# A change to a kernel

A Trainium2 kernel in raw Bass. Each change is traced through the code before it is run; then its result is given, and at the end why.

## The inputs

From the reference program:

~~~python
kernel_name = 'mk_perceiver_d4_seqx_r4_dc8f76'
~~~

The reference program's inputs, by name, type and shape:

~~~text
x: float32 [32, 64, 256]
ctx_1024: float32 [32, 256, 256]
mask_Bx1x1xS2_fk0: float32 [32, 1, 1, 256]
L0_xattn_Wq: float32 [256, 256]
L0_xattn_bq: float32 [256]
L0_xattn_Wk: float32 [256, 256]
L0_xattn_bk: float32 [256]
L0_xattn_Wv: float32 [256, 256]
L0_xattn_bv: float32 [256]
L0_xattn_Wo: float32 [256, 256]
L0_xattn_bo: float32 [256]
L0_attn_gamma: float32 [256]
L0_attn_beta: float32 [256]
L0_attn_Wqkv: float32 [256, 768]
L0_attn_Wout: float32 [256, 256]
L0_ffn_gW1: float32 [256, 256]
L0_ffn_gb1: float32 [256]
L0_ffn_gW2: float32 [8, 256]
L0_ffn_gb2: float32 [8]
L0_ffn_eW1: float32 [8, 1024, 256]
L0_ffn_eb1: float32 [8, 1024]
L0_ffn_eW2: float32 [8, 256, 1024]
L0_ffn_eb2: float32 [8, 256]
L1_xattn_ln_l_w: float32 [256]
L1_xattn_ln_l_b: float32 [256]
L1_xattn_ln_c_w: float32 [256]
L1_xattn_ln_c_b: float32 [256]
L1_xattn_Wq: float32 [256, 1024]
L1_xattn_Wkv: float32 [256, 2048]
L1_xattn_Wo: float32 [1024, 256]
L1_xattn_bo: float32 [256]
L1_attn_wq: float32 [256, 256]
L1_attn_wk: float32 [256, 256]
L1_attn_wv: float32 [256, 256]
L1_attn_wo: float32 [256, 256]
L1_attn_gn_w: float32 [256]
L1_attn_gn_b: float32 [256]
L1_ffn_Wg: float32 [256, 8]
L1_ffn_W_in: float32 [8, 256, 1024]
L1_ffn_W_out: float32 [8, 512, 256]
L2_attn_Wqkv: float32 [768, 256]
L2_attn_bqkv: float32 [768]
L2_attn_Wo: float32 [256, 256]
L2_attn_bo: float32 [256]
L2_attn_wq: float32 [16]
L2_attn_wk: float32 [16]
L2_ffn_tile_sigs: float32 [8, 32]
L2_ffn_W: float32 [8, 256, 256]
L2_ffn_b: float32 [8, 256]
L3_xattn_Wq: float32 [256, 256]
L3_xattn_bq: float32 [256]
L3_xattn_Wk: float32 [256, 256]
L3_xattn_bk: float32 [256]
L3_xattn_Wv: float32 [256, 256]
L3_xattn_bv: float32 [256]
L3_xattn_Wo: float32 [256, 256]
L3_xattn_bo: float32 [256]
L3_attn_W_zf: float32 [256, 128]
L3_attn_b_zf: float32 [128]
L3_attn_W_hf: float32 [256, 128]
L3_attn_b_hf: float32 [128]
L3_attn_W_zs: float32 [256, 128]
L3_attn_b_zs: float32 [128]
L3_attn_W_hs: float32 [256, 128]
L3_attn_b_hs: float32 [128]
L3_attn_W_g: float32 [256, 256]
L3_attn_b_g: float32 [256]
L3_ffn_w_gate: int32 [768, 256]
L3_ffn_w_up: int32 [768, 256]
L3_ffn_w_down: int32 [256, 768]
~~~

## The kernel

This version passes the check below. Parts that the changes do not touch are left out, as marked.

~~~python
import math
from contextlib import ExitStack, contextmanager
import concourse.bass as bass
from concourse import mybir
ALU = mybir.AluOpType
ACT = mybir.ActivationFunctionType
F32 = mybir.dt.float32
I32 = mybir.dt.int32
R32 = mybir.dt.float32r
AX_X = mybir.AxisListType.X
P = 128
BATCH = 32
SEQ = 64
DIM = 256
KC = DIM // P
TOKENS = BATCH * SEQ
TILES = TOKENS // P
NKEY = 256
# ... lines 19 to 34 left out
        def ps(name, shape, dt=F32):
            return ctx.enter_context(nc.psum_tensor(unique(name), shape, dt))
        def sem(name):
            s = nc.alloc_semaphore(unique(name))
            sems.append(s)
            return s
# ... lines 41 to 47 left out
    def __init__(self, eng, sem, base=0):
        self.eng, self.sem, self.base, self.n = eng, sem, base, 0
# ... lines 50 to 73 left out
        def sem(name):
            s = nc.alloc_semaphore(unique(name))
            sems.append(s)
            return s
# ... lines 78 to 88 left out
class CrossWeights:
    NCT = 4
    def __init__(self, sb, sem, d, ctxT, wkv=None, bk=None, bv=None, ctx=None, wo=None, bo=None):
        self.d, self.ctxT, self.ctx, self.wkv, self.bk, self.bv, self.wo, self.bo = d, ctxT, ctx, wkv, bk, bv, wo, bo
        self.OWN = wkv is not None
        self.CT = [sb("ca_ctxT", [P, KC, NKEY]) for _ in range(self.NCT)]
# ... lines 95 to 97 left out
        self.s_ct = [sem(f"ctx{u}_loaded") for u in range(self.NCT)]
# ... lines 99 to 112 left out
    def load_context(self, sp, b):
        u = b % self.NCT
        sp.dma_start(self.CT[u][:, :, :], self.ctxT[b // 2, b % 2].rearrange("(c p) s -> p c s", p=P)).then_inc(self.s_ct[u], 16)
# ... lines 116 to 136 left out
    def prepare(self, pool):
        for u in range(2):
            pool.memset(self.V[u][:, :, :, :, :], 0.0 if self.OWN else 1.0).then_inc(self.s_set, 1)
        if self.OWN:
# ... lines 141 to 144 left out
            for b in range(2):
                pool.wait_ge(self.s_ct[b], 16)
                pool.tensor_copy(self.CH[b][:, :, :], self.CT[b][:, :, :]).then_inc(self.s_ch, 1)
# ... lines 148 to 375 left out
class ExpertWeights:
    E, F = 8, 512
    CAP = -(-2 * TOKENS * 5 // (8 * 4))
    def __init__(self, nc, sb, sem, d):
# ... lines 380 to 392 left out
        self.s_wg, self.s_c, self.s_wi, self.s_wo = sem("wg_loaded"), sem("constants_loaded"), sem("win_loaded"), sem("wout_loaded")
# ... lines 394 to 399 left out
    def load(self, sp):
        d = self.d
        sp.dma_start(self.WG[:, :, :], rows_to_sbuf(d["L1_ffn_Wg"])).then_inc(self.s_wg, 16)
        sp.dma_start(self.OR[:, :], d["expert_order"]).then_inc(self.s_c, 16)
        sp.dma_start(self.BE[:, :], d["before"]).then_inc(self.s_c, 16)
        sp.dma_start(self.BASE[:, :], d["queue_starts"]).then_inc(self.s_c, 16)
        sp.dma_start(self.SPARE[:, :], d["spare_rows"]).then_inc(self.s_c, 16)
# ... lines 407 to 424 left out
    def __init__(self, sb, sem, X, XNT, ident, ST, twice=False, affine=None, residual=False):
        self.X, self.XNT, self.ident, self.ST = X, XNT, ident, ST
# ... lines 427 to 506 left out
def layernorm_transposed(nc, X, XNT, ident, ST, twice=False, affine=None, residual=False, rows=None, by_position=False, fresh=False,
                         loads=(), prepare=None, logits=None):
# ... lines 509 to 705 left out
def cross_attention(nc, X, ST, QT, ident, ones, held, norm, mask=None, loads=(), ahead=None):
# ... lines 707 to 709 left out
    GR, NR = KC, 4
# ... lines 711 to 719 left out
    with stage(nc) as (sb, ps, sem):
        NCT = held.NCT
        CT, V, S16, HALF = held.CT, held.V, held.S16, held.HALF
        KT = [sb("ca_kT", [P, KC, NKEY]) for _ in range(2)] if OWN else None
        QB = [sb("ca_q_spread", [P, GR, 2, SEQ]) for _ in range(2)]
        PR = [sb("ca_probs", [P, 8, NKEY]) for _ in range(2)]
        PT = [sb("ca_probsT", [P, 8, 2, P]) for _ in range(2)]
        nmax = [sb("ca_neg_max", [P, 8]) for _ in range(2)]
# ... lines 728 to 745 left out
        psS = ps("ca_scores", [P, NR, 512])
# ... lines 747 to 761 left out
        s_rb, s_ri, s_rt, s_o, s_at = sem("inv_sums_spread"), sem("inv_sums_ready"), sem("inv_sumsT_ready"), sem("attended"), sem("attendedT_ready")
        NW = 16 * (6 if OWN else 2)
        with nc.Block() as block:
            @block.sync
            def _(sp):
                def load(b):
                    if b >= NCT:
                        if OWN:
                            sp.wait_ge(s_cl, b - NCT + 1)
                        else:
                            sp.wait_ge(s_s, (b - NCT + 1) * 2)
# ... lines 773 to 788 left out
            def _(pool):
                def spread(b):
# ... lines 791 to 794 left out
                    nc.gpsimd.tensor_tensor(QB[b % 2][:, :, :, :], q, m, ALU.mult).then_inc(s_q, 1)
                def spread_inverse(b):
                    pool.wait_ge(s_ri, b + 1)
                    if b >= 2:
                        pool.wait_ge(s_o, b - 1)
# ... lines 800 to 829 left out
                for b in range(NB):
                    spread_inverse(b)
                    if b + 2 < NB:
# ... lines 833 to 835 left out
                        if not OWN:
                            pool.wait_ge(s_o, b + 1)
# ... lines 838 to 845 left out
            def _(pe):
# ... lines 847 to 865 left out
                def scores(b, ns):
# ... lines 867 to 869 left out
                    else:
                        pe.wait_ge(s_ct[b % NCT], 16 * (b // NCT + 1))
# ... lines 872 to 899 left out
                def attend(b):
# ... lines 901 to 922 left out
                    last.then_inc(s_o, 1)
# ... lines 924 to 971 left out
            def _(act):
                def exponentiate(b, n):
                    act.wait_ge(s_mx, 2 * b + n + 1)
                    for a in range(4):
                        p = 4 * n + a
                        last = nc.scalar.activation(PR[b % 2][:, p, :], psS[:, p // 2, (p % 2) * NKEY:(p % 2 + 1) * NKEY], ACT.Exp,
                                                    bias=nmax[b % 2][:, p:p + 1], accum_out=sums[b % 2][:, p:p + 1])
                    last.then_inc(s_e, 1)
                def turned(b, n):
                    u = 4 * b + 2 * n
                    act.wait_ge(s_t, u + 1)
                    nc.scalar.copy(PT[b % 2][:, 4 * n:4 * n + 2, :, :].rearrange("p a c q -> p (a c) q"), psT[u % len(psT)][:, :, :]).then_inc(s_ta, 1)
                def keys(b):
                    act.wait_ge(s_fill, PLACE[("K", b)] + 1)
                    for g in range(GR):
                        last = nc.scalar.activation(KT[b % 2][:, g, :], psA2[:, g, :], ACT.Identity, bias=BK[:, g:g + 1])
                    last.then_inc(s_empty, 1)
                def high(b):
                    act.wait_ge(s_ct[b % NCT], 16 * (b // NCT + 1))
                    if b >= NCT:
                        act.wait_ge(s_fill, PLACE[("V", b - NCT)] + 1)
                    nc.scalar.copy(CH[b % NCT][:, :, :], CT[b % NCT][:, :, :]).then_inc(s_ch, 1)
# ... lines 994 to 1001 left out
                for b in range(NB):
# ... lines 1003 to 1011 left out
                    if OWN and b + NCT < NB:
                        high(b + NCT)
            @block.vector
            def _(dve):
                def largest(b, n):
                    dve.wait_ge(s_s, 2 * b + n + 1)
                    nc.vector.tensor_reduce(nmax[b % 2][:, 4 * n:4 * n + 4], psS[:, 2 * n:2 * n + 2, :].rearrange("p r (g k) -> p r g k", g=GR),
                                            AX_X, ALU.max, negate=True).then_inc(s_mx, 1)
                def turned(b, n):
                    u = 4 * b + 2 * n + 1
                    dve.wait_ge(s_t, u + 1)
                    nc.vector.tensor_copy(PT[b % 2][:, 4 * n + 2:4 * n + 4, :, :].rearrange("p a c q -> p (a c) q"), psT[u % len(psT)][:, :, :]).then_inc(s_td, 1)
# ... lines 1024 to 1027 left out
                def low(b):
                    dve.wait_ge(s_ch, b + 1)
                    nc.vector.tensor_tensor(CL[b % NCT][:, :, :], CT[b % NCT][:, :, :], CH[b % NCT][:, :, :].bitcast(F32),
# ... lines 1031 to 1036 left out
                def attended(b):
                    dve.wait_ge(s_o, b + 1)
                    at = AT[b // 2 % 2][:, :, (b % 2) * SEQ:(b % 2 + 1) * SEQ]
                    nc.vector.tensor_reduce(RT[:, :, :], psO[:, P:3 * P].rearrange("p (g h q) -> p g q h", g=GR, h=2), AX_X,
                                            ALU.add).then_inc(s_rt, 1)
                    dve.wait_ge(s_rt, b + 1)
                    nc.vector.tensor_tensor(at, psO[:, 0:P].rearrange("p (g q) -> p g q", g=GR), RT[:, :, :], ALU.mult).then_inc(s_at, 1)
# ... lines 1044 to 1051 left out
                if mask is not None:
                    nc.vector.tensor_copy(ONE[:, :], ones[:, :]).then_inc(s_one, 1)
                    nc.vector.tensor_reduce(LOW[:, :], ident[:, 1:P:32], AX_X, ALU.add, negate=True).then_inc(s_one, 1)
                dve.wait_ge(s_w, NW)
                nc.vector.tensor_reduce(PAR[:, :], S16[:, :].rearrange("p (a h) -> p h a", h=2), AX_X, ALU.add).then_inc(s_const, 1)
# ... lines 1057 to 1066 left out
                for b in range(NB):
# ... lines 1068 to 1080 left out
                    attended(b)
                    if OWN and b + NCT < NB:
                        low(b + NCT)
# ... lines 1084 to 1087 left out
def plain_cross_attention(nc, X, QT, ident, held, norm, loads, ahead):
    NB = BATCH
    GR, NR = KC, 4
# ... lines 1091 to 1102 left out
    with stage(nc) as (sb, ps, sem):
        NCT = held.NCT
        CT, V, S16 = held.CT, held.V, held.S16
        QB = [sb("px_q_spread", [P, GR, 2, SEQ]) for _ in range(2)]
        PR = [sb("px_exponentials", [P, 8, NKEY]) for _ in range(2)]
        PT = [sb("px_exponentialsT", [P, 8, 2, P]) for _ in range(2)]
        nmax = [sb("px_neg_max", [P, 8]) for _ in range(2)]
        UB = [sb("px_attended_and_sums", [P, 4, P]) for _ in range(2)]
        rinv = sb("px_inv_sums", [P, 2, 8])
        O = [sb("px_attended", [P, DIM]) for _ in range(2)]
        PAR = sb("px_head_parity", [P, 2])
        psS = ps("px_scores", [P, NR, 512])
        psT = [ps("px_flipped", [P, 512]) for _ in range(3)]
        psO = ps("px_out", [P, 512])
        s_w, s_set, s_ct, s_vr = held.s_w, held.s_set, held.s_ct, held.s_vr
        s_par, s_q, s_s, s_mx, s_e = sem("parity_ready"), sem("queries_spread"), sem("scores_ready"), sem("max_ready"), sem("exponentials_ready")
        s_t, s_ta, s_td = sem("exponentials_flipped"), sem("exponentialsT_by_act"), sem("exponentialsT_by_dve")
        s_o, s_u, s_uf = sem("attended"), sem("attended_copied"), sem("attended_flipped")
        s_ri, s_od, s_x = sem("inv_sums_ready"), sem("attended_divided"), sem("x_updated")
        def bank(f):
            return psT[PLACE[f] % 3]
        with nc.Block() as block:
            @block.sync
            def _(sp):
                def load(b):
                    if b >= NCT:
                        sp.wait_ge(s_s, (b - NCT + 1) * 2)
# ... lines 1130 to 1133 left out
                for b in range(NCT):
# ... lines 1135 to 1138 left out
                for b in range(NCT, NB):
                    load(b)
            @block.gpsimd
            def _(pool):
                def spread(b):
                    if b >= 2:
                        pool.wait_ge(s_s, (b - 1) * 2)
                    q = QT[:, :, b * SEQ:(b + 1) * SEQ].unsqueeze(2).broadcast_to([P, GR, 2, SEQ])
                    m = PAR[:, :].unsqueeze(1).unsqueeze(3).broadcast_to([P, GR, 2, SEQ])
                    nc.gpsimd.tensor_tensor(QB[b % 2][:, :, :, :], q, m, ALU.mult).then_inc(s_q, 1)
# ... lines 1149 to 1154 left out
                for b in range(NB):
# ... lines 1156 to 1159 left out
                    if b + 2 < NB:
                        pool.wait_ge(s_o, b + 1)
# ... lines 1162 to 1170 left out
            def _(pe):
# ... lines 1172 to 1177 left out
                            pe.wait_ge(s_od, n + 1)
                        else:
                            pe.wait_ge(s_td if k % 2 else s_ta, 2 * n + k // 2 + 1)
                    return bank(f)
                def scores(b, n):
                    pe.wait_ge(s_q, b + 1)
                    pe.wait_ge(s_ct[b % NCT], 16 * (b // NCT + 1))
                    if b:
                        pe.wait_ge(s_e, 2 * (b - 1) + n + 1)
                    for g in range(GR):
                        for r in (2 * n, 2 * n + 1):
                            rows = slice(32 * r, 32 * r + 32)
                            last = nc.tensor.matmul(psS[:, r, g * NKEY:(g + 1) * NKEY], QB[b % 2][rows, g, :, :].rearrange("p h q -> p (h q)"),
                                                    CT[b % NCT][rows, g, :], start=True, stop=True)
                    last.then_inc(s_s, 1)
                def flip(b, n):
                    pe.wait_ge(s_e, 2 * b + n + 1)
                    for h in range(2):
                        dst = claim(("P", b, 2 * n + h))
                        for a in range(2):
                            for c in range(2):
                                k = 2 * a + c
                                last = nc.tensor.transpose(dst[:, k * P:(k + 1) * P], PR[b % 2][:, 4 * n + 2 * h + a, c * P:(c + 1) * P], ident[:, :])
                        last.then_inc(s_t, 1)
                def attend(b):
# ... lines 1203 to 1205 left out
                    if b:
                        pe.wait_ge(s_u, b)
                    for h in range(2):
                        for g in range(GR):
                            at = (2 * h + g) * SEQ
                            for c in range(2):
                                for r in range(NR):
                                    last = nc.tensor.matmul(psO[32 * r:32 * r + 32, at:at + SEQ],
                                                            V[b % 2][:, c, g * NR + r, 2 * h:2 * h + 2, :].rearrange("p a d -> p (a d)"),
                                                            PT[b % 2][:, 2 * r + g, c, h * SEQ:(h + 1) * SEQ], start=(c == 0), stop=(c == 1))
                    last.then_inc(s_o, 1)
                def turn_attended(i):
                    dst = claim(("U", i, 0))
                    pe.wait_ge(s_u, 2 * i + 2)
                    for k in range(4):
                        last = nc.tensor.transpose(dst[:, k * P:(k + 1) * P], UB[i % 2][:, k, :], ident[:, :])
                    last.then_inc(s_uf, 1)
                pe.wait_ge(s_w, 32)
                pe.wait_ge(s_set, 2)
# ... lines 1225 to 1238 left out
                    attend(b)
                turn_attended(TILES - 1)
            @block.scalar
            def _(act):
                def exponentiate(b, n):
                    act.wait_ge(s_mx, 2 * b + n + 1)
                    for a in range(4):
                        p = 4 * n + a
                        last = nc.scalar.activation(PR[b % 2][:, p, :], psS[:, p // 2, (p % 2) * NKEY:(p % 2 + 1) * NKEY], ACT.Exp,
                                                    bias=nmax[b % 2][:, p:p + 1])
                    last.then_inc(s_e, 1)
                def turned(b, n):
                    act.wait_ge(s_t, 4 * b + 2 * n + 1)
                    nc.scalar.copy(PT[b % 2][:, 4 * n:4 * n + 2, :, :].rearrange("p a c q -> p (a c q)"), bank(("P", b, 2 * n))[:, :]).then_inc(s_ta, 1)
                def attended(b):
                    i = b // 2
                    act.wait_ge(s_o, b + 1)
# ... lines 1256 to 1260 left out
                for b in range(NB):
# ... lines 1262 to 1266 left out
                        exponentiate(b + 1, 0)
                    attended(b)
                    if b + 1 < NB:
                        exponentiate(b + 1, 1)
            @block.vector
            def _(dve):
                def largest(b, n):
                    dve.wait_ge(s_s, 2 * b + n + 1)
                    nc.vector.tensor_reduce(nmax[b % 2][:, 4 * n:4 * n + 4], psS[:, 2 * n:2 * n + 2, :].rearrange("p r (g k) -> p r g k", g=GR),
                                            AX_X, ALU.max, negate=True).then_inc(s_mx, 1)
                def turned(b, n):
                    dve.wait_ge(s_t, 4 * b + 2 * n + 2)
                    nc.vector.tensor_copy(PT[b % 2][:, 4 * n + 2:4 * n + 4, :, :].rearrange("p a c q -> p (a c q)"),
                                          bank(("P", b, 2 * n + 1))[:, :]).then_inc(s_td, 1)
                def divide(i):
                    got = bank(("U", i, 0))[:, :].rearrange("p (h m k d) -> p h m k d", h=2, m=8, k=2)
                    dve.wait_ge(s_uf, i + 1)
# ... lines 1284 to 1295 left out
                nc.vector.tensor_reduce(PAR[:, :], S16[:, :].rearrange("p (a h) -> p h a", h=2), AX_X, ALU.add).then_inc(s_par, 1)
# ... lines 1297 to 1311 left out
def clipped_cross_attention(nc, X, ST, XNT, QT, ident, ones, held, clip):
    NB, M, D = BATCH, 8, 64
# ... lines 1314 to 1330 left out
    with stage(nc) as (sb, ps, sem):
# ... lines 1332 to 1334 left out
        CT = sb("cc_ctxT", [P, KC, NKEY])
        CH = [sb("cc_ctxT_high", [P, KC, NKEY], R32) for _ in range(2)]
        CL = [sb("cc_ctxT_low", [P, KC, NKEY], R32) for _ in range(2)]
        KT = sb("cc_kT", [P, M, NKEY])
        V = sb("cc_v", [P, 2, HEADS, D + 1])
        PT = [sb("cc_probsT", [P, 2, M, SEQ]) for _ in range(2)]
# ... lines 1341 to 1344 left out
        psS = [ps("cc_scores", [P, 2, M, SEQ]) for _ in range(2)]
        psA = [ps("cc_shared", [P, 512]) for _ in range(2)]
        psO = ps("cc_out", [P, 2, 512])
        psC = [psS[k][:, 0, :, :].rearrange("p m q -> p (m q)") for k in range(2)]
        psT = psS[1][:, 0, :, :].rearrange("p m q -> p (m q)")
        psW = psS[0][:, 1, 0:4, :].rearrange("p m q -> p (m q)")
# ... lines 1351 to 1357 left out
        s_o, s_rd, s_at = sem("attended"), sem("inv_sums_ready"), sem("attended_scaled")
# ... lines 1359 to 1363 left out
        with nc.Block() as block:
# ... lines 1365 to 1378 left out
            def _(pool):
# ... lines 1380 to 1382 left out
                for b in range(NB):
                    if b == 0:
                        for q in range(4):
                            t = slice(q * TILES // 4, (q + 1) * TILES // 4)
                            nc.gpsimd.tensor_tensor(X[:, t, :], X[:, t, :], BB[:, :].unsqueeze(1).broadcast_to([P, TILES // 4, DIM]),
                                                    ALU.add).then_inc(s_xb, 1)
                    if GB <= b + 3 < NB:
                        pool.wait_ge(s_o, b)
                        held.normalise(pool, b + 3)
                    if b == 1:
                        pool.wait_ge(s_wo, 16)
                        for q in range(4):
                            m = slice(2 * q, 2 * q + 2)
# ... lines 1396 to 1399 left out
            def _(pe):
# ... lines 1401 to 1404 left out
                def flip(b):
# ... lines 1406 to 1410 left out
                    for c in range(KC):
                        for k in range(2):
                            last = nc.tensor.transpose(dst[:, c * NKEY + k * P:c * NKEY + (k + 1) * P],
                                                       held.rows_of(b // GB)[:, t + k, c * P:(c + 1) * P], ident[:, :])
                    last.then_inc(s_cf, 1)
                def keys(b, k):
# ... lines 1417 to 1420 left out
                    for j in range(2):
                        cols = slice((2 * k + j) * P, (2 * k + j + 1) * P)
# ... lines 1423 to 1452 left out
                def attend(b):
# ... lines 1454 to 1464 left out
                    last.then_inc(s_o, 1)
# ... lines 1466 to 1507 left out
            def _(act):
                def context(b):
# ... lines 1510 to 1517 left out
                    nc.scalar.copy(CH[b % 2][:, :, :], CT[:, :, :]).then_inc(s_ch, 1)
# ... lines 1519 to 1522 left out
                def exponentiate(b, k):
                    act.wait_ge(s_s, 2 * b + k + 1)
                    nc.scalar.activation(PT[k][:, :, :, :].rearrange("p h m q -> p (h m q)"),
                                         psS[k][:, :, :, :].rearrange("p h m q -> p (h m q)"), ACT.Exp, scale=D ** -0.5).then_inc(s_e, 1)
# ... lines 1527 to 1555 left out
            def _(dve):
                def low(b):
                    dve.wait_ge(s_ch, b + 1)
                    nc.vector.tensor_tensor(CL[b % 2][:, :, :], CT[:, :, :], CH[b % 2][:, :, :].bitcast(F32), ALU.subtract).then_inc(s_cl, 1)
# ... lines 1560 to 1567 left out
                def attended(b):
                    dve.wait_ge(s_o, b + 1)
# ... lines 1570 to 1616 left out
def linear_attention(nc, X, ST, XNT, ident, held, norm):
# ... lines 1618 to 1620 left out
    with stage(nc) as (sb, ps, sem):
# ... lines 1622 to 1639 left out
        s_m, s_kv, s_o, s_d, s_a = sem("kv_summed"), sem("kv_ready"), sem("out_ready"), sem("dve_step"), sem("attended_ready")
        s_at, s_atc, s_y, s_x = sem("attended_flipped"), sem("attendedT_ready"), sem("out_projected"), sem("x_updated")
        with nc.Block() as block:
# ... lines 1643 to 1649 left out
            def _(pe):
# ... lines 1651 to 1670 left out
                def attend(i):
# ... lines 1672 to 1677 left out
                    last.then_inc(s_o, 1)
# ... lines 1679 to 1716 left out
            def _(act):
# ... lines 1718 to 1721 left out
                def exponentiate(i):
                    act.wait_ge(s_low, i + 1)
                    nc.scalar.activation(ex[:, :, :], low[:, :, :], ACT.Exp).then_inc(s_ex, 1)
# ... lines 1725 to 1746 left out
            def _(dve):
# ... lines 1748 to 1767 left out
                def divide(i):
                    link = Chain(dve, s_d, i * 2)
                    dve.wait_ge(s_o, i + 1)
# ... lines 1771 to 1802 left out
def mixed_experts(nc, X, XNT, ident, ones, held, held_by_position):
    E, DFF, TC = 8, 1024, 512
    NT = TOKENS // TC
    with ExitStack() as outer:
# ... lines 1807 to 1809 left out
        GR = keep("me_gate_rows", [P, SEQ, BATCH])
        with stage(nc) as (sb, ps, sem):
# ... lines 1812 to 1821 left out
            s_m, s_g, s_o = sem("mean_ready"), sem("gates_projected"), sem("gates_spread")
            jobs = [(m, t) for m in range(KC) for t in range(NT)]
            with nc.Block() as block:
# ... lines 1825 to 1828 left out
                def _(pe):
# ... lines 1830 to 1838 left out
                    pe.wait_ge(s_o, 3)
# ... lines 1840 to 1853 left out
                def _(dve):
                    SPC = TC // BATCH
                    nc.vector.tensor_reduce(FM[:, :], ident[:, :].rearrange("p (r o e) -> p o r e", r=4, o=4),
                                            mybir.AxisListType.XY, ALU.add).then_inc(s_o, 1)
                    dve.wait_ge(s_w, 64)
                    nc.vector.tensor_copy(W2[:, :, :].rearrange("p c (j e) -> p c j e", e=E),
                                          W2S[:, :, :].unsqueeze(2).broadcast_to([P, KC, P // E, E])).then_inc(s_o, 1)
                    nc.vector.tensor_copy(B2[:, :].rearrange("p (j e) -> p j e", e=E),
                                          B2S[:, :].unsqueeze(1).broadcast_to([1, P // E, E])).then_inc(s_o, 1)
                    for n, (m, t) in enumerate(jobs):
                        dve.wait_ge(s_r, n + 1)
                        nc.vector.tensor_reduce(HM[:, m, t * SPC:(t + 1) * SPC], hid[n % 2][:, :].rearrange("p (s b) -> p s b", b=BATCH),
                                                AX_X, ALU.add).then_inc(s_p, 1)
                    dve.wait_ge(s_p, len(jobs))
                    nc.vector.tensor_scalar(HA[:, :, :], HM[:, :, :], 1.0 / BATCH, None, ALU.mult).then_inc(s_m, 1)
                    dve.wait_ge(s_o, 3)
                    dve.wait_ge(s_g, 1)
                    G = psG[:, 0:SEQ]
                    for o in range(4):
                        nc.vector.tensor_scalar(GB[:, :, :, o], G.rearrange("p (h s) -> p h s", h=2), FM[:, o:o + 1], None,
                                                ALU.mult).then_inc(s_o, 1)
                    nc.vector.tensor_copy(GR[:, :, :], G.unsqueeze(2).broadcast_to([P, SEQ, BATCH])).then_inc(s_o, 1)
                    dve.wait_ge(s_o, 8)
# ... lines 1877 to 1912 left out
        S = [ps("mx_ps", [P, 4, 512]) for _ in range(2)]
# ... lines 1914 to 2166 left out
def route_tokens(nc, XN, ones, held):
    E, CAP = held.E, held.CAP
    CHOICES = 2 * TILES
# ... lines 2170 to 2174 left out
    with stage(nc) as (sb, ps, sem):
        OR, BE, BASE, SPARE, psL, s_c0 = held.OR, held.BE, held.BASE, held.SPARE, held.psL, held.s_c
        Z = sb("rt_zeros", [P, 8, DIM])
        S = [P, TILES, E]
        C = [P, CHOICES, E]
# ... lines 2180 to 2196 left out
        psR, psT, psI, psN = ps("rt_psr", [P, 512]), ps("rt_pst", [P, 512]), ps("rt_psi", [P, 512]), ps("rt_psn", [P, 512])
# ... lines 2198 to 2202 left out
        with nc.Block() as block:
# ... lines 2204 to 2238 left out
            def _(act):
# ... lines 2240 to 2242 left out
                nc.scalar.activation(PRB[:, :, :], L[:, :, :], ACT.Exp).then_inc(s_e, 1)
# ... lines 2244 to 2251 left out
            def _(dve):
# ... lines 2253 to 2270 left out
                PT = psT[:, 0:CHOICES * E].rearrange("p (t e) -> p t e", e=E)
# ... lines 2272 to 2328 left out
def routed_experts(nc, X, ST, XNT, XN, ident, held):
    E, F, CAP = held.E, held.F, held.CAP
    NF = F // P
    CHOICES = 2 * TILES
    QT = CAP // P
    HALF = CAP // 2
# ... lines 2335 to 2562 left out
def normed_heads(nc, X, XNT, QKT, VA, ident, held, norm):
    NX, NR, NS, LAG = 7, 6, 3, 4
    with stage(nc) as (sb, ps, sem):
# ... lines 2566 to 2569 left out
        sq = [sb("nh_squares", [P, 2 * DIM]) for _ in range(NS)]
# ... lines 2571 to 2576 left out
        s_one, s_eps, s_xh, s_xl, s_p, s_b, s_v, s_sq = (sem("zeros_set"), sem("eps_set"), sem("x_high_ready"), sem("x_low_ready"), sem("projected"),
                                                         sem("qk_ready"), sem("values_ready"), sem("squares_ready"))
        s_r, s_rt, s_ri, s_n, s_f, s_out = (sem("squares_summed"), sem("root_taken"), sem("inverse_root_ready"), sem("normed"),
                                            sem("flipped"), sem("stored"))
        with nc.Block() as block:
# ... lines 2582 to 2632 left out
            def _(act):
# ... lines 2634 to 2637 left out
                def square(t):
# ... lines 2639 to 2641 left out
                    nc.scalar.activation(sq[t % NS][:, :], RAW[t % NR][:, :], ACT.Square).then_inc(s_sq, 1)
# ... lines 2643 to 2669 left out
            def _(dve):
                def take(t):
                    dve.wait_ge(s_p, t + 1)
                    if t >= NR:
                        dve.wait_ge(s_f, t - NR + 1)
                    nc.vector.tensor_tensor(RAW[t % NR][:, :], psQ[t % 2][:, :], B[:, 0:2 * DIM], ALU.add).then_inc(s_b, 1)
# ... lines 2676 to 2678 left out
                def sum_squares(t):
                    dve.wait_ge(s_sq, t + 1)
                    nc.vector.tensor_reduce(R[:, t, :], sq[t % NS][:, :].rearrange("p (h d) -> p h d", d=16), AX_X, ALU.add).then_inc(s_r, 1)
# ... lines 2682 to 2693 left out
def softmax_attention(nc, X, ST, QKT, VA, ident, held):
    NR = 4
    with stage(nc) as (sb, ps, sem):
        WO, H8, s_w = held.WO, held.H8, held.s_w
        PAR = sb("sm_head_parity", [P, 2])
        QB = [sb("sm_q_spread", [P, KC, 2, 2, SEQ]) for _ in range(2)]
# ... lines 2700 to 2702 left out
        PR = [sb("sm_probs", [P, 16, SEQ]) for _ in range(2)]
        total = sb("sm_sums", [P, 16])
        rinv = [sb("sm_inv_sums", [P, 16]) for _ in range(2)]
        PT = [sb("sm_probsT", [P, 8, P]) for _ in range(2)]
        AT = [sb("sm_attendedT", [P, KC, P]) for _ in range(2)]
        psS = ps("sm_pss", [P, NR, 512])
# ... lines 2709 to 2714 left out
        s_t, s_ta, s_td, s_o, s_at, s_y, s_x = (sem("probs_flipped"), sem("first_probsT_ready"), sem("last_probsT_ready"),
                                                sem("attended"), sem("attendedT_ready"), sem("out_projected"), sem("x_updated"))
        with nc.Block() as block:
# ... lines 2718 to 2745 left out
            def _(pe):
                def scores(i):
# ... lines 2748 to 2750 left out
                    for g in range(KC):
                        for b in range(2):
                            at = i * P + b * SEQ
                            for r in range(NR):
                                rows = slice(32 * r, 32 * r + 32)
                                last = nc.tensor.matmul(psS[:, r, (2 * g + b) * SEQ:(2 * g + b + 1) * SEQ],
                                                        QB[i % 2][rows, g, b, :, :].rearrange("p h q -> p (h q)"),
                                                        QKT[rows, 2 + g, at:at + SEQ], start=True, stop=True)
                    last.then_inc(s_s, 1)
                def flip(i, n):
# ... lines 2761 to 2763 left out
                    for a in range(4):
                        p = 4 * n + a
                        last = nc.tensor.transpose(psT[n][:, a, :], PR[i % 2][:, 2 * p:2 * p + 2, :].rearrange("p b k -> p (b k)"), ident[:, :])
                    last.then_inc(s_t, 1)
                def attend(i):
# ... lines 2769 to 2773 left out
                    for g in range(KC):
                        for h in range(2):
                            for r in range(NR):
                                for b in range(2):
                                    rows = slice(b * SEQ, (b + 1) * SEQ)
                                    last = nc.tensor.matmul(psO[b][32 * r:32 * r + 32, g * SEQ:(g + 1) * SEQ],
                                                            VA[rows, i, g * NR + r, 2 * h:2 * h + 2, :].rearrange("p a d -> p (a d)"),
                                                            PT[i % 2][rows, 2 * r + g, h * SEQ:(h + 1) * SEQ], start=(h == 0), stop=(h == 1))
                    last.then_inc(s_o, 1)
# ... lines 2783 to 2804 left out
            def _(act):
                def exponentiate(i):
                    if i >= 2:
                        act.wait_ge(s_p, i - 1)
                    for n in range(2):
                        act.wait_ge(s_mv, 2 * i + n + 1)
                        nc.scalar.activation(EX[i % 2][:, 8 * n:8 * n + 8, :].rearrange("p a k -> p (a k)"),
                                             SC[:, 8 * n:8 * n + 8, :].rearrange("p a k -> p (a k)"), ACT.Exp).then_inc(s_e, 1)
                def turned(i):
                    act.wait_ge(s_t, 2 * i + 1)
                    nc.scalar.copy(PT[i % 2][:, 0:4, :], psT[0][:, :, :]).then_inc(s_ta, 1)
                    act.wait_ge(s_t, 2 * i + 2)
                    nc.scalar.copy(PT[i % 2][:, 4:8, :], psT[1][:, :, :]).then_inc(s_td, 1)
                def attended(i):
                    act.wait_ge(s_o, i + 1)
# ... lines 2820 to 2823 left out
                for i in range(TILES):
# ... lines 2825 to 2827 left out
                    attended(i)
            @block.vector
            def _(dve):
                def take(i):
                    dve.wait_ge(s_s, i + 1)
                    four = psS[:, :, 0:4 * SEQ].rearrange("p r (a k) -> p r a k", k=SEQ)
                    nc.vector.tensor_reduce(most[:, :], four, AX_X, ALU.max).then_inc(s_mx, 1)
# ... lines 2835 to 2841 left out
                def add_up(i):
                    dve.wait_ge(s_e, 2 * i + 2)
                    nc.vector.tensor_reduce(total[:, :], EX[i % 2][:, :, :], AX_X, ALU.add).then_inc(s_sum, 1)
# ... lines 2845 to 2856 left out
                nc.vector.tensor_reduce(PAR[:, :], H8[:, :].rearrange("p (a h) -> p h a", h=2), AX_X, ALU.add).then_inc(s_par, 1)
# ... lines 2858 to 2867 left out
def retention_attention(nc, X, ST, QKT, VA, held):
    NR = 4
    with stage(nc) as (sb, ps, sem):
        WO, H8, DEC, SH, GN, s_w = held.WO, held.H8, held.DEC, held.SH, held.GN, held.s_w
        PAR = sb("rn_head_parity", [P, 2])
        QB = [sb("rn_q_spread", [P, KC, 2, 2, SEQ]) for _ in range(2)]
        PT = [sb("rn_weightsT", [P, 8, P]) for _ in range(2)]
        row_sum = sb("rn_row_sums", [P, 2, KC])
        mean = sb("rn_means", [P, 2, KC])
        C = [sb("rn_centered", [P, 2, KC, SEQ]) for _ in range(2)]
        sq = sb("rn_squares", [P, 2, KC, SEQ])
        sq_sum = sb("rn_square_sums", [P, 2, KC])
        var, std = sb("rn_vars", [P, 2, KC]), sb("rn_stds", [P, 2, KC])
        rstd, scale = sb("rn_rstds", [P, 2, KC]), sb("rn_scales", [P, 2, KC])
        AT = [sb("rn_attendedT", [P, KC, P]) for _ in range(2)]
        psS = ps("rn_pss", [P, NR, 512])
        psO = ps("rn_pso", [P, 2, 512])
        psM, psY = ps("rn_psm", [P, 512]), ps("rn_psy", [P, 512])
        s_const, s_q, s_s, s_e = (sem("constants_ready"), sem("queries_spread"), sem("scores_ready"),
                                       sem("weightsT_ready"))
        s_o, s_rs, s_gm, s_mc, s_c, s_sq, s_ss, s_gv = (sem("attended"), sem("row_sums_ready"), sem("means_spread"), sem("means_ready"),
                                                        sem("centered"), sem("squares_ready"), sem("square_sums_ready"),
                                                        sem("vars_spread"))
        s_va, s_rt, s_rc, s_sc, s_at, s_y, s_x = (sem("vars_ready"), sem("stds_ready"), sem("rstds_ready"), sem("scales_ready"),
                                                  sem("attendedT_ready"), sem("out_projected"), sem("x_updated"))
        with nc.Block() as block:
            @block.gpsimd
            def _(pool):
                pool.wait_ge(s_const, 2)
                for i in range(TILES):
                    if i >= 2:
                        pool.wait_ge(s_s, i - 1)
                    for g in range(KC):
                        q = QKT[:, g, i * P:(i + 1) * P].rearrange("p (b q) -> p b q", b=2).unsqueeze(2).broadcast_to([P, 2, 2, SEQ])
                        m = PAR[:, :].unsqueeze(1).unsqueeze(3).broadcast_to([P, 2, 2, SEQ])
                        last = nc.gpsimd.tensor_tensor(QB[i % 2][:, g, :, :, :], q, m, ALU.mult)
                    last.then_inc(s_q, 1)
            @block.tensor
            def _(pe):
                def scores(i):
# ... lines 2908 to 2910 left out
                    for g in range(KC):
                        for r in range(NR):
                            for b in range(2):
                                rows, at = slice(32 * r, 32 * r + 32), i * P + b * SEQ
                                last = nc.tensor.matmul(psS[b * SEQ:(b + 1) * SEQ, r, g * P:(g + 1) * P], QKT[rows, 2 + g, at:at + SEQ],
                                                        QB[i % 2][rows, g, b, :, :].rearrange("p h q -> p (h q)"), start=True, stop=True)
                    last.then_inc(s_s, 1)
                def attend(i):
                    pe.wait_ge(s_e, i + 1)
                    if i:
                        pe.wait_ge(s_c, i)
                    for g in range(KC):
                        for h in range(2):
                            for r in range(NR):
                                for b in range(2):
                                    rows = slice(b * SEQ, (b + 1) * SEQ)
                                    last = nc.tensor.matmul(psO[32 * r:32 * r + 32, b, g * SEQ:(g + 1) * SEQ],
                                                            VA[rows, i, g * NR + r, 2 * h:2 * h + 2, :].rearrange("p a d -> p (a d)"),
                                                            PT[i % 2][rows, 2 * r + g, h * SEQ:(h + 1) * SEQ], start=(h == 0), stop=(h == 1))
                    last.then_inc(s_o, 1)
                def means(i):
                    pe.wait_ge(s_rs, i + 1)
                    if i:
                        pe.wait_ge(s_va, i)
                    nc.tensor.matmul(psM[:, 0:4], SH[:, :], row_sum[:, :, :].rearrange("p b g -> p (b g)"), start=True, stop=True).then_inc(s_gm, 1)
                def variances(i):
                    pe.wait_ge(s_ss, i + 1)
                    nc.tensor.matmul(psM[:, 0:4], SH[:, :], sq_sum[:, :, :].rearrange("p b g -> p (b g)"), start=True, stop=True).then_inc(s_gv, 1)
# ... lines 2939 to 2961 left out
                        output(i - 2)
                variances(TILES - 1)
                output(TILES - 2)
                output(TILES - 1)
            @block.scalar
            def _(act):
                def squares(i):
                    act.wait_ge(s_c, i + 1)
                    if i:
                        act.wait_ge(s_ss, i)
                    nc.scalar.activation(sq[:, :, :, :], C[i % 2][:, :, :, :], ACT.Square).then_inc(s_sq, 1)
                def roots(i):
                    act.wait_ge(s_va, i + 1)
                    nc.scalar.activation(std[:, :, :], var[:, :, :], ACT.Sqrt).then_inc(s_rt, 1)
                def result(i):
                    act.wait_ge(s_sc, i + 1)
                    if i >= 2:
                        act.wait_ge(s_y, i - 1)
                    for b in range(2):
                        for g in range(KC):
                            last = nc.scalar.activation(AT[i % 2][:, g, b * SEQ:(b + 1) * SEQ], C[i % 2][:, b, g, :], ACT.Identity,
# ... lines 2983 to 2994 left out
            def _(dve):
                def decay(i):
                    dve.wait_ge(s_s, i + 1)
                    if i >= 2:
                        dve.wait_ge(s_o, i - 1)
                    nc.vector.tensor_tensor(PT[i % 2][:, :, :].rearrange("p (r g) n -> p r g n", r=NR),
                                            psS[:, :, 0:2 * P].rearrange("p r (g n) -> p r g n", g=KC),
                                            DEC[:, :, :, :].rearrange("p g (r h) q -> p r g (h q)", r=NR), ALU.mult).then_inc(s_e, 1)
                O = psO[:, :, 0:P].rearrange("p b (g q) -> p b g q", g=KC)
                def sums(i):
                    dve.wait_ge(s_o, i + 1)
                    if i:
                        dve.wait_ge(s_gm, i)
                    nc.vector.tensor_reduce(row_sum[:, :, :], O, AX_X, ALU.add).then_inc(s_rs, 1)
                def center(i):
                    dve.wait_ge(s_gm, i + 1)
                    nc.vector.tensor_copy(mean[:, :, :].rearrange("p b g -> p (b g)"), psM[:, 0:4]).then_inc(s_mc, 1)
                    dve.wait_ge(s_mc, i + 1)
                    if i >= 2:
                        dve.wait_ge(s_at, i - 1)
                    nc.vector.tensor_tensor(C[i % 2][:, :, :, :], O, mean[:, :, :].unsqueeze(3).broadcast_to([P, 2, KC, SEQ]),
                                            ALU.subtract).then_inc(s_c, 1)
                def square_sums(i):
                    dve.wait_ge(s_sq, i + 1)
                    if i:
                        dve.wait_ge(s_gv, i)
                    nc.vector.tensor_reduce(sq_sum[:, :, :], sq[:, :, :, :], AX_X, ALU.add).then_inc(s_ss, 1)
                def variance(i):
                    dve.wait_ge(s_gv, i + 1)
                    if i:
                        dve.wait_ge(s_rt, i)
                    nc.vector.tensor_scalar(var[:, :, :].rearrange("p b g -> p (b g)"), psM[:, 0:4], EPS, None, ALU.add).then_inc(s_va, 1)
                def scales(i):
                    dve.wait_ge(s_rt, i + 1)
                    nc.vector.reciprocal(rstd[:, :, :], std[:, :, :]).then_inc(s_rc, 1)
# ... lines 3030 to 3041 left out
                nc.vector.tensor_reduce(PAR[:, :], H8[:, :].rearrange("p (a h) -> p h a", h=2), AX_X, ALU.add).then_inc(s_const, 1)
                nc.vector.tensor_scalar(SH[:, :], SH[:, :], 1.0 / (SEQ * 16), None, ALU.mult).then_inc(s_const, 1)
                decay(0)
                for i in range(TILES):
                    sums(i)
                    if i:
                        variance(i - 1)
                    if i + 1 < TILES:
                        decay(i + 1)
                    center(i)
                    if i:
                        scales(i - 1)
                    if i >= 2:
                        update(i - 2)
                    square_sums(i)
                    if i >= 2:
                        statistics(i - 2)
                variance(TILES - 1)
                scales(TILES - 1)
                update(TILES - 2)
                update(TILES - 1)
                statistics(TILES - 2)
                statistics(TILES - 1)
def choose_tiles(nc, X, ident, ones, WHICH, BT, d):
    E = 8
    with stage(nc) as (sb, ps, sem):
# ... lines 3068 to 3078 left out
        psS, psT, psB = ps("ct_pss", [P, 512]), ps("ct_pst", [P, 512]), ps("ct_psb", [P, KC, SEQ])
# ... lines 3080 to 3082 left out
        with nc.Block() as block:
# ... lines 3084 to 3097 left out
            def _(pe):
                pe.wait_ge(s_w, 80)
                pe.wait_ge(s_sn, 1)
                nc.tensor.matmul(psS[:, 0:E], PE_[:, :], SN[:, :], start=True, stop=True).then_inc(s_sc, 1)
                pe.wait_ge(s_oh, 1)
                nc.tensor.transpose(psT[0:E, 0:P], OH[:, 0, :], ident[:, :])
                nc.tensor.matmul(psS[0:1, 0:SEQ], which[0:SEQ, :], ident[0:SEQ, 0:SEQ], start=True, stop=True).then_inc(s_t, 1)
# ... lines 3105 to 3109 left out
            def _(dve):
# ... lines 3111 to 3116 left out
                link(nc.vector.tensor_copy(SCR[:, 0, :], psS[:, 0:E]))
                first_maximum(nc, link, OH[:, :, :], top[:, :], scr[:, :], SCR[:, :, :], OR[:, :], [P, 1, E])
                link(nc.vector.tensor_tensor(RK[:, :], OH[:, 0, :], OR[:, :], ALU.mult))
                link(nc.vector.tensor_reduce(which[:, :], RK[:, :], AX_X, ALU.add))
                nc.vector.tensor_scalar(which[:, :], which[:, :], -1.0, float(E), ALU.mult, ALU.add).then_inc(s_oh, 1)
                dve.wait_ge(s_t, 1)
                nc.vector.tensor_copy(WHICH[:, :], psS[0:1, 0:SEQ])
# ... lines 3124 to 3231 left out
def gated_recurrence(nc, X, ST, XNT, ident, held, aside, norm):
    TC = 512
    NT = TOKENS // TC
    with stage(nc) as (sb, ps, sem):
        W, WG, B, BG, s_w = held.W, held.WG, held.B, held.BG, held.s_w
        Z, K, V = (sb("gr_z", [P, 2, TC]), sb("gr_keep", [P, 2, TC]), sb("gr_input", [P, 2, TC]))
# ... lines 3238 to 3246 left out
        s_h, s_g, s_ga, s_o, s_t, s_x = (sem("h_ready"), sem("gate_projected"), sem("gate_ready"), sem("out_ready"),
                                         sem("out_flipped"), sem("x_updated"))
        with nc.Block() as block:
# ... lines 3250 to 3255 left out
            def _(pe):
# ... lines 3257 to 3274 left out
                def flip(t):
                    pe.wait_ge(s_o, 2 * t + 2)
# ... lines 3277 to 3301 left out
            def _(act):
# ... lines 3303 to 3307 left out
                def out_gate(t, m):
                    act.wait_ge(s_g, 2 * t + m + 1)
                    if t:
                        act.wait_ge(s_o, 2 * (t - 1) + m + 1)
# ... lines 3312 to 3325 left out
            def _(dve):
# ... lines 3327 to 3339 left out
                def gated(t, m):
# ... lines 3341 to 3343 left out
                    nc.vector.tensor_tensor(O[:, m, :], GA[:, m, :], H[t % 2][:, m, :], ALU.mult).then_inc(s_o, 1)
# ... lines 3345 to 3515 left out
        X = ctx.enter_context(nc.sbuf_tensor("x_resident", [P, TILES, DIM], F32))
# ... lines 3517 to 3683 left out
~~~

## The check

Each version is built for the chip and then run in the instruction-level simulator with its race detector on. The run must end, and the outputs must be finite and agree with the reference within bounds. A version can fail by a data race, a semaphore race, a deadlock, NaN or inf, wrong values, a read of memory that it has not written, or a refusal by the build. The simulator fills memory that was never written with NaN and refuses most reads of bytes that still belong to an earlier tile.

## Change 1, to the kernel above

~~~diff
--- before.py
+++ after.py
@@ -1111,7 +1111,8 @@
         rinv = sb("px_inv_sums", [P, 2, 8])
         O = [sb("px_attended", [P, DIM]) for _ in range(2)]
         PAR = sb("px_head_parity", [P, 2])
-        psS = ps("px_scores", [P, NR, 512])
+        psR = ps("px_scores", [P, NR, 512])
+        psS = psR[:, :, :].rearrange("p r (g k) -> p g r k", g=GR)
         psT = [ps("px_flipped", [P, 512]) for _ in range(3)]
         psO = ps("px_out", [P, 512])
         s_w, s_set, s_ct, s_vr = held.s_w, held.s_set, held.s_ct, held.s_vr
@@ -1184,11 +1185,10 @@
                     pe.wait_ge(s_ct[b % NCT], 16 * (b // NCT + 1))
                     if b:
                         pe.wait_ge(s_e, 2 * (b - 1) + n + 1)
-                    for g in range(GR):
-                        for r in (2 * n, 2 * n + 1):
-                            rows = slice(32 * r, 32 * r + 32)
-                            last = nc.tensor.matmul(psS[:, r, g * NKEY:(g + 1) * NKEY], QB[b % 2][rows, g, :, :].rearrange("p h q -> p (h q)"),
-                                                    CT[b % NCT][rows, g, :], start=True, stop=True)
+                    for r in range(NR):
+                        rows = slice(32 * r, 32 * r + 32)
+                        last = nc.tensor.matmul(psS[:, n, r, :], QB[b % 2][rows, n, :, :].rearrange("p h q -> p (h q)"),
+                                                CT[b % NCT][rows, n, :], start=True, stop=True)
                     last.then_inc(s_s, 1)
                 def flip(b, n):
                     pe.wait_ge(s_e, 2 * b + n + 1)
@@ -1212,7 +1212,7 @@
                                 for r in range(NR):
                                     last = nc.tensor.matmul(psO[32 * r:32 * r + 32, at:at + SEQ],
                                                             V[b % 2][:, c, g * NR + r, 2 * h:2 * h + 2, :].rearrange("p a d -> p (a d)"),
-                                                            PT[b % 2][:, 2 * r + g, c, h * SEQ:(h + 1) * SEQ], start=(c == 0), stop=(c == 1))
+                                                            PT[b % 2][:, NR * g + r, c, h * SEQ:(h + 1) * SEQ], start=(c == 0), stop=(c == 1))
                     last.then_inc(s_o, 1)
                 def turn_attended(i):
                     dst = claim(("U", i, 0))
@@ -1244,7 +1244,7 @@
                     act.wait_ge(s_mx, 2 * b + n + 1)
                     for a in range(4):
                         p = 4 * n + a
-                        last = nc.scalar.activation(PR[b % 2][:, p, :], psS[:, p // 2, (p % 2) * NKEY:(p % 2 + 1) * NKEY], ACT.Exp,
+                        last = nc.scalar.activation(PR[b % 2][:, p, :], psS[:, n, a, :], ACT.Exp,
                                                     bias=nmax[b % 2][:, p:p + 1])
                     last.then_inc(s_e, 1)
                 def turned(b, n):
@@ -1272,7 +1272,7 @@
             def _(dve):
                 def largest(b, n):
                     dve.wait_ge(s_s, 2 * b + n + 1)
-                    nc.vector.tensor_reduce(nmax[b % 2][:, 4 * n:4 * n + 4], psS[:, 2 * n:2 * n + 2, :].rearrange("p r (g k) -> p r g k", g=GR),
+                    nc.vector.tensor_reduce(nmax[b % 2][:, 4 * n:4 * n + 4], psS[:, n, :, :],
                                             AX_X, ALU.max, negate=True).then_inc(s_mx, 1)
                 def turned(b, n):
                     dve.wait_ge(s_t, 4 * b + 2 * n + 2)
~~~

### Trace

**Step 1. The diff, hunk by hunk.**
- Hunk 1: the PSUM tensor `px_scores` `[P, 4, 512]` fp32 is renamed `psR`. `psS` becomes a rearranged view `[P, 2, 4, 256]` in order (g, r, k).
- Hunk 2: `scores(b, n)` now takes g = n with r = 0..3, in place of r in (2n, 2n+1) with both g. It still has four matmuls and one increment of `s_s`.
- Hunk 3: `attend` indexes `PT` with `NR * g + r` in place of `2 * r + g`.
- Hunk 4: `exponentiate` reads `psS[:, n, a, :]`.
- Hunk 5: `largest` reads `psS[:, n, :, :]`.

**Step 2. The view.** One r row is 512 × 4 = 2048 bytes, exactly one bank, so `psR` covers four banks. The element (p, g, r, k) sits in bank r at column 256g + k. `psS[:, 1, 2, :]` is bank 2, columns 256..511, 1024 bytes within one bank. Dim 0 stays the partition, so the pattern is legal. `psT` and `psO` keep their sizes: 4 + 3 + 1 = 8 banks, as before. `psS` is defined under that name before the block bodies use it.

**Step 3. Are the matmuls well formed?** For n = 0, r = 3: `QB[b % 2][96:128, 0]` is `[32, 128]`, `CT[...][96:128, 0, :]` is `[32, 256]`, and the output is `[128, 256]` in bank 3. Row tile r always writes bank r, so four row tiles running together go to four banks. Different row tiles of one tiling mode writing one bank and quadrant, unordered, would be an error on TensorE, but that does not arise here. Each matmul is a group by itself with `start=True, stop=True`. A `first_mm` in the second half of a bank clears bits, not data, so the first half's scores survive.

**Step 4. Do the indices agree?** Before, index p of `PR` meant r = p // 2, g = p % 2, hence 2r + g. Now `exponentiate` writes p = 4n + a from (g = n, r = a), hence p = 4g + r. `largest(b, n)` reduces `[P, 4, 256]` over the last axis to four values in r order, written to `nmax[4n:4n+4]`, and `bias=nmax[..][:, p:p + 1]` uses the same order. `flip` reads `PR[4n + 2h + a]`. The copies put blocks 4n..4n+1 and 4n+2..4n+3 into the same places of `PT`. `attend` then reads `PT[NR * g + r]` against `V[..., g * NR + r, ...]`. For g = 1, r = 2 both sides name block 6. Values agree.

**Step 5. The counts.** `s_s` still rises by one per (b, n), from 2b to 2b + 2. `load` waits for `(b - NCT + 1) * 2` and `spread` for `(b - 1) * 2`, which mean both halves are done. The second half now reads all rows of `CT` and `QB`, and these waits cover it. No semaphore value changes.

**Step 6. Which banks does each half touch?**
- Before: n = 0 used banks 0 and 1, n = 1 used banks 2 and 3. TensorE could write one pair while VectorE or ScalarE read the other.
- After: n = 0 uses columns 0..255 of banks 0, 1, 2 and 3. n = 1 uses columns 256..511 of the same four banks.

The bytes of the halves are disjoint; the banks are not. The Trainium skill's PSUM page says that two of TensorE, VectorE and ScalarE on one bank and quadrant at once collide, also at disjoint columns, and that reads against reads count. Do the waits keep the engines apart?

**Step 7. First trip, b = 0.** `scores(0, 0)` ends with `last.then_inc(s_s, 1)`, so `s_s` = 1. VectorE's `largest(0, 0)` has `dve.wait_ge(s_s, 2 * b + n + 1)`, that is 1, and starts reading columns 0..255 of banks 0..3 on all partitions. `scores(0, 1)` waits `pe.wait_ge(s_q, 1)` and `pe.wait_ge(s_ct[0], 16)`, both already met by `scores(0, 0)`. The wait under `if b:` is skipped. So nothing within `scores(0, 1)` waits for `s_mx` or any later event. It writes columns 256..511 of banks 0..3 while `largest(0, 0)` reads them. The call order on TensorE is in left-out lines 1225 to 1238. If the two calls stand together, the read and the writes are unordered. An unseen wait between them cannot be ruled out by print.

**Step 8. A pair that TensorE's order does not affect.** `largest(0, 0)` raises `s_mx` to 1 and ScalarE's `exponentiate(0, 0)` passes `act.wait_ge(s_mx, 1)`. It reads `psS[:, 0, a, :]`, banks 0, 1, 2, 3 in turn. VectorE's `largest(0, 1)` waits only for `s_s` = 2. It reads columns 256..511 of the same four banks. It has no wait on `s_e`, and `exponentiate(0, 0)` has none on `s_mx` = 2. ScalarE and VectorE therefore read the same banks and quadrants with nothing printed between them. In the previous layout these were banks 0, 1 against 2, 3.

**Step 9. Middle trip, b = 5.** `scores(5, 0)` waits `s_e` ≥ 2·4 + 0 + 1 = 9, which means `exponentiate(4, 0)` is done. `exponentiate(4, 1)` raises `s_e` to 10 and may still be reading columns 256..511 of banks 0..3. TensorE writes columns 0..255 of those banks. That wait was enough when n = 0 owned banks 0 and 1; now it clears half of each bank only. A `flip(4, 1)` placed earlier on TensorE would wait for `s_e` = 10, but the order is not printed. The last trip, b = 31, has the same shape: `largest(31, 1)` needs `s_s` = 64 and nothing ties it to the end of `exponentiate(31, 0)`.

**Step 10. Other failures.** No wait was added or removed, so a new deadlock has no source. Each block of scores is written before `s_s` announces it, so no unwritten read appears. VectorE takes one PSUM input and ScalarE one, both fp32 and aligned. `bank(...)`, `psO` and `UB` are untouched.

**Step 11. Weighing.** Shapes, indices and counts hold together, so wrong values from the relabelling are not expected. The weak point is the split of each bank between the halves. The semaphores order the halves by bytes, yet `largest(b, 1)` against `exponentiate(b, 0)`, and TensorE's writes of one half against reads of the other, share banks with no printed wait between them. The ScalarE against VectorE pair rests wholly on printed waits. The forecast is a PSUM bank conflict at the first batch; the remaining doubt is the left-out call order and how strictly disjoint columns are treated.

Verdict before the run: it fails with a data race (chance of passing: 12 in 100).

### Result

The version failed with a data race.

~~~text
PsumBankConflict: PSUM bank conflict (core 0): DVE READ(s20_px_scores_1) and the earlier PE WRITE(s20_px_scores_1) both use PSUM bank 0, partitions 0-31, and nothing orders them: the earlier instruction is PE instruction #16129 and engine DVE is only synchronized with PE instructions through #16128.
Prior Instruction I-27604 :  PE Matmult wait:S[h_ctx0_loaded_2]>=16 out=[dt.float32@s20_px_scores_1_set+256:[[2048, 128], [1, 256]]] in=[dt.float32@h_ca_ctxT_5_set+256:[[512, 32], [1, 256]], dt.float32@s20_px_q_spread_1_set+128:[[256, 32], [1, 128]]] start_tensor_calc=True stop_tensor_calc=True tile_size=(32, 128) tile_position=(0, 0) 
Current Instruction I-30597 : DVE TensorReduce wait:S[s20_scores_ready_5]>=1 out=[dt.float32@s20_px_neg_max_1_set:[[8, 128], [1, 4]]] in=[dt.float32@s20_px_scores_1_set:[[2048, 128], [512, 4], [1, 256]]] op=AluOpType.max axis=AxisListType.X negate=True  update:S[s20_max_ready_2]++1
~~~

## Trying a fix

Step 7 found it: PE #16129, `scores(0, 1)` at +256 in bank 0, is unordered with DVE's `largest(0, 0)`, waiting `s20_scores_ready_5` ≥ 1 and synchronized through PE #16128. Steps 8 and 9 add two pairs; one shared bank set needs phases: both writes, maxima, exponentials.

~~~diff
--- before.py
+++ after.py
@@ -1182,13 +1182,16 @@
                     return bank(f)
                 def scores(b, n):
+                    if n:
+                        return
                     pe.wait_ge(s_q, b + 1)
                     pe.wait_ge(s_ct[b % NCT], 16 * (b // NCT + 1))
                     if b:
-                        pe.wait_ge(s_e, 2 * (b - 1) + n + 1)
-                    for r in range(NR):
-                        rows = slice(32 * r, 32 * r + 32)
-                        last = nc.tensor.matmul(psS[:, n, r, :], QB[b % 2][rows, n, :, :].rearrange("p h q -> p (h q)"),
-                                                CT[b % NCT][rows, n, :], start=True, stop=True)
-                    last.then_inc(s_s, 1)
+                        pe.wait_ge(s_e, 2 * b)
+                    for g in range(GR):
+                        for r in range(NR):
+                            rows = slice(32 * r, 32 * r + 32)
+                            last = nc.tensor.matmul(psS[:, g, r, :], QB[b % 2][rows, g, :, :].rearrange("p h q -> p (h q)"),
+                                                    CT[b % NCT][rows, g, :], start=True, stop=True)
+                        last.then_inc(s_s, 1)
                 def flip(b, n):
                     pe.wait_ge(s_e, 2 * b + n + 1)
@@ -1242,5 +1245,5 @@
             def _(act):
                 def exponentiate(b, n):
-                    act.wait_ge(s_mx, 2 * b + n + 1)
+                    act.wait_ge(s_mx, 2 * b + 2)
                     for a in range(4):
                         p = 4 * n + a
@@ -1272,5 +1275,5 @@
             def _(dve):
                 def largest(b, n):
-                    dve.wait_ge(s_s, 2 * b + n + 1)
+                    dve.wait_ge(s_s, 2 * b + 2)
                     nc.vector.tensor_reduce(nmax[b % 2][:, 4 * n:4 * n + 4], psS[:, n, :, :],
                                             AX_X, ALU.max, negate=True).then_inc(s_mx, 1)
~~~

Both halves are written in the slot of `scores(b, 0)`, after `s_e` reaches 2b. Maxima start at `s_s` = 2b + 2 and exponentials at `s_mx` = 2b + 2, so the three engines take turns on the four banks. `s_s` still rises twice per batch. The risk is a deadlock: `scores(b + 1, 0)` now needs `exponentiate(b, 1)`, which follows `attended(b - 1)`. That is harmless if, as is likely, the left-out order calls it after `attend(b - 1)`. Chance of passing: 85 in 100.

The patched version passed the check.

The pass confirms the cure and that the left-out call order does not deadlock; the forecast guessed at that order. The patched version was not run on a chip. It keeps four row tiles over four banks, but gives up overlap between TensorE, VectorE and ScalarE on the scores. "needs phases" is too strong: write, maximum and exponential for each half in turn would also order them. No run tested the three hunks apart.

## Why change 1 failed

The rule is on the Trainium skill's PSUM page: two engines on one bank and 32-partition quadrant need an order, even when their bytes are disjoint. Before the change half 0 owned banks 0 and 1 and half 1 owned banks 2 and 3, and that is what made the same waits enough. The change put both halves in all four banks, so `scores(0, 1)` may write bank 0 while `largest(0, 0)` reads it. A chip would be harmed where the accesses overlap: the page reports `PSUM_COLLISION` and wrong reads even at disjoint columns.

The trace in hindsight. Step 7 decided it. Its doubt about "an unseen wait between them" is settled: #16129 directly follows #16128, and nothing orders it against the read.

Step 8 is false in "A pair that TensorE's order does not affect", and Step 11 repeats it with "rests wholly on printed waits". `largest(0, 1)` needs `s_s` = 2 from `scores(0, 1)`. Were `flip(0, 0)`, which waits for `s_e` >= 1, issued before it, that would order `exponentiate(0, 0)` first. The message rules that out on the first trip. VectorE's own order matters too: a `turned(0, 0)` before `largest(0, 1)` would wait for `flip(0, 0)`, and those calls stand in left-out lines.

Step 9's "nothing ties it" rests on the same unseen order. Its pairs, and the ScalarE against VectorE pair, are not in the message; the patched version orders them by the waits for `s_e` >= 2b, `s_s` >= 2b + 2 and `s_mx` >= 2b + 2, whatever the left-out order.

To carry over. When a change redraws which part of a PSUM tensor each semaphore-guarded half owns, list the banks and quadrants of each half, not only its bytes, and check each wait against every other engine that may still be using those banks in those quadrants.
